# A change to a kernel

A Trainium2 kernel in raw Bass. Each change is traced through the code before it is run; then its result is given, and at the end why.

## The inputs

From the reference program:

~~~python
kernel_name = 'mk_prb_d1_jaxref_r4_9d34b8'
_drawn_inputs = setup_inputs
def setup_inputs(seed: int=0):
    np.random.seed(seed)
    _w = jnp.asarray
    def _L0_attn_setup():
        import jax, jax.numpy as jnp
        import numpy as np
        B, L, C, H, W = (4, 1024, 256, 16, 128)
        D = C // H
        STRIDE = W // 2
        def _local_attention(x, w_qkv, b_qkv, w_out, b_out):
            b, l, c = x.shape
            pad = -l % W
            x = jnp.pad(x, ((0, 0), (0, pad), (0, 0)))
            lp = l + pad
            qkv = (x @ w_qkv + b_qkv).reshape(b, lp, 3, H, D).transpose(2, 0, 3, 1, 4)
            q, k, v = (qkv[0], qkv[1], qkv[2])
            nw = (lp - W) // STRIDE + 1
            idx = jnp.arange(nw)[:, None] * STRIDE + jnp.arange(W)[None, :]
            qw = q[:, :, idx, :]
            kw = k[:, :, idx, :]
            vw = v[:, :, idx, :]
            scores = jnp.einsum('bhnqd,bhnkd->bhnqk', qw, kw) / jnp.sqrt(jnp.float32(D))
            probs = jax.nn.softmax(scores, axis=-1)
            ow = jnp.einsum('bhnqk,bhnkd->bhnqd', probs, vw)
            o = ow.transpose(0, 2, 3, 1, 4).reshape(b, nw * W, c)
            o = o @ w_out + b_out
            return o[:, :l, :]
        key = jax.random.key(seed)
        k0, k1, k2 = jax.random.split(key, 3)
        s = 0.02
        return {'x': jax.random.normal(k0, (B, L, C), jnp.float32), 'w_qkv': jax.random.normal(k1, (C, 3 * C), jnp.float32) * s, 'b_qkv': jnp.zeros((3 * C,), jnp.float32), 'w_out': jax.random.normal(k2, (C, C), jnp.float32) * s, 'b_out': jnp.zeros((C,), jnp.float32)}
    _L0_attn_in = _L0_attn_setup()
    def _L0_ffn_setup():
        import jax, jax.numpy as jnp
        import numpy as np
        TOP_K = 2
        key = jax.random.key(seed)
        k1, k2, k3, k4 = jax.random.split(key, 4)
        B, T, D, H, E = (2, 512, 256, 512, 8)
        x = jax.random.normal(k1, (B, T, D), dtype=jnp.float32)
        w12 = jax.random.normal(k2, (E, 2 * H, D), dtype=jnp.float32) * D ** (-0.5)
        w3 = jax.random.normal(k3, (E, D, H), dtype=jnp.float32) * H ** (-0.5)
        gate_w = jax.random.normal(k4, (E, D), dtype=jnp.float32) * D ** (-0.5)
        return {'x': x, 'w12': w12, 'w3': w3, 'gate_w': gate_w}
    _L0_ffn_in = _L0_ffn_setup()
    _d = {'L0_attn_x': _L0_attn_in['x'], 'L0_attn_w_qkv': _L0_attn_in['w_qkv'], 'L0_attn_b_qkv': _L0_attn_in['b_qkv'], 'L0_attn_w_out': _L0_attn_in['w_out'], 'L0_attn_b_out': _L0_attn_in['b_out'], 'L0_ffn_w12': _L0_ffn_in['w12'], 'L0_ffn_w3': _L0_ffn_in['w3'], 'L0_ffn_gate_w': _L0_ffn_in['gate_w']}
    _x0 = _d['L0_attn_x']
    _d['L0_attn_x'] = jax.random.normal(jax.random.fold_in(jax.random.key(seed), 1), (8, 512, 256), dtype=_x0.dtype)
    del _x0
    return _d
def setup_inputs(seed=0):
    import zlib
    import numpy as np
    out = dict(_drawn_inputs(seed))
    spreads = {'L0_attn_b_qkv': (0.0, 0.285), 'L0_attn_b_out': (0.0, 0.1)}
    factors = {'L0_attn_w_qkv': 7.014}
    for name, (base, spread) in spreads.items():
        noise = np.random.default_rng([zlib.crc32(name.encode()), seed]).standard_normal(out[name].shape)
        drawn = base * np.exp(spread * noise) if base else spread * noise
        out[name] = jnp.asarray(drawn.astype(out[name].dtype))
    for name, factor in factors.items():
        out[name] = (out[name] * factor).astype(out[name].dtype)
    return out
~~~

## The kernel

This version passes the check below. Parts that the changes do not touch are left out, as marked.

~~~python
# ... lines 1 to 4 stand in the diff
F32 = mybir.dt.float32
BF16 = mybir.dt.bfloat16
F32R = mybir.dt.float32r
I32 = mybir.dt.int32
U32 = mybir.dt.uint32
# ... lines 10 to 15 stand in the diff
TB = L // P
NT = B * TB
H, HD = 16, 16
WIN, STRIDE = 128, 64
NWIN = L // WIN
SPAN = STRIDE * (NWIN - 1) + WIN
HH = H // 2
UNITS = 2 * NWIN
HQ = HH // 2
# ... lines 25 to 27 left out
SLOT_TILES = (2 * B * L + E * (P - 1)) // P
XS_TILES = SLOT_TILES + 1
KT = 2 * NT
DUMP_ROW = 2 * B * L
EARLY = 4
LATE = 6
PLACES_POOL = 48
LAST = B - 1
EXTRA = 2
WE = NC_D * 2 * FH + FC * D
EPS = 1e-5
BANK = 512
FAR = -3.0e38
ROUND = 1.5 * 2.0 ** 23
Q_LEVELS = (0, 0, 1, 0, 2, 1)
K_LEVELS = (0, 1, 0, 2, 0, 1)
NLEV = len(Q_LEVELS)
STK = NLEV * HD
BLOCKS = (0, 2, 1, 3)
# ... lines 47 to 72 stand in the diff
def layer(nc, x, wqkv, bqk, bv, wout, bout, gate, wexp, out):
    with ExitStack() as ctx:
        def sb(name, shape, dt=F32):
            return ctx.enter_context(nc.sbuf_tensor(name, shape, dt))
# ... lines 77 to 79 left out
        def sem(name):
            return ctx.enter_context(nc.semaphore(name))
        xn_dram = nc.dram_tensor("xn_scratch", (B * L, D), F32, kind="Internal").ap()
        ys_dram = nc.dram_tensor("ys_scratch", (DUMP_ROW + SLOT_TILES * P, D), F32, kind="Internal").ap()
        pd_dram = nc.dram_tensor("parts_scratch", (B, NPART, 2, H, HD, SPAN), BF16, kind="Internal").ap()
        xt_dram = nc.dram_tensor("xt_scratch", (B, P, NC_D, SPAN), F32, kind="Internal").ap()
        rows_dram = nc.dram_tensor("rows_scratch", (EXTRA * L, D), F32, kind="Internal").ap()
# ... lines 87 to 114 stand in the diff
        REST = WORK[:, at:at + SPAN]
        at += SPAN
        XNT = WORK[:, at:at + NC_D * SPAN].rearrange("p (c t) -> p c t", c=NC_D)
        at += NC_D * SPAN
        PT = WORK[:, at:at + 4 * BANK].rearrange("p (r n) -> p r n", r=4)
        assert at + 4 * BANK <= 4928
        at = 0
        def work(n):
            nonlocal at
            at += n
            assert at <= 4928
            return WORK[:, at - n:at]
# ... lines 127 to 136 stand in the diff
            at += n
            assert at <= E * WE
            v = WALL[:, at - n:at]
            return v if dt == F32 else v.bitcast(dt)
        at = EARLY * WE
# ... lines 142 to 155 left out
        at = LATE * WE
# ... lines 157 to 163 left out
        EJF = temp(XS_TILES)
        CF = temp(E + NINT)
# ... lines 166 to 168 left out
        LANE = CF[:, n:n + P]
        KTI = CF[:, n + P:n + P + KT]
        LANE_OWN = CF[:, n + P + KT:n + P + KT + 1]
        DUMP = CF[:, n + P + KT + 1:n + P + KT + 1 + XS_TILES]
        SLOTF = temp(KT).rearrange("p (k t) -> p k t", k=2)
        TILE, IN_TILE, TMPS = (temp(KT) for _ in range(3))
# ... lines 175 to 186 stand in the diff
        YG = WALL[:, 0:2 * NT * D].rearrange("p (t k d) -> p t k d", k=2, d=D)
        XR = WALL[:, 2 * NT * D:].rearrange("p (t d) -> p t d", d=D)
        PS = ctx.enter_context(nc.psum_tensor("PS", [P, 8 * BANK], F32))
        def bank(k, n=1):
# ... lines 191 to 196 stand in the diff
        FIRST_STEP = NT // 4
        BV_BANK = bank(1)[:, NT * E:NT * E + D]
# ... lines 199 to 203 left out
        consts_in = sem("consts_in")
        consts_made = sem("consts_made")
# ... lines 206 to 210 left out
        values_taken = sem("values_taken")
        temps_done = sem("temps_done")
        xt_out = sem("xt_out")
        xnt_in = sem("xnt_in")
# ... lines 215 to 225 left out
        t_full, t_free = sem("t_full"), sem("t_free")
        w_full, w_free = sem("w_full"), sem("w_free")
        s_full, s_free = sem("s_full"), sem("s_free")
# ... lines 229 to 234 stand in the diff
        parts_out = sem("parts_out")
        stack_in = [[sem(f"stack_in{par}_{half}") for half in range(2)] for par in range(2)]
# ... lines 237 to 239 left out
        y_stored = sem("y_stored")
# ... lines 241 to 250 left out
        rest_in = [sem("rest_in0"), sem("rest_in1")]
        extra_in = [sem("extra_in0"), sem("extra_in1")]
        extra_ready = sem("extra_ready")
        pool_step = sem("pool_step")
# ... lines 255 to 266 stand in the diff
        def low_part(eng, j, k, half):
            weights = weights_of(eng, j, half)
            eng.wait_ge(high_ready[half], j + 1)
            eng.tensor_tensor(out=WS[:, 1 - k, half, 1], in0=weights, in1=WS[:, 1 - k, half, 0].bitcast(F32),
                              op=ALU.subtract).then_inc(low_ready[half], 1)
        @block.sync
        def _(sp):
            xv = x.rearrange("(t p) d -> p t d", p=P)
            for g in range(4):
                sp.dma_start(XN[:, 8 * g:8 * g + 8, :], xv[:, 8 * g:8 * g + 8, :]).then_inc(x_in[g], 16)
            nv = xn_dram.rearrange("(t p) d -> p t d", p=P)
            for g in range(4):
                sp.wait_ge(xn_ready, 8 * g + 8)
# ... lines 280 to 286 stand in the diff
                        sp.wait_ge(parts_ready, nb * 4 + (2 * half + i + 1))
                        for l in range(NPART):
                            sp.dma_start(of(l, blk // 2, half), PARTS[:, l, blk, :]).then_inc(parts_out, 16)
                def back(half):
                    sp.wait_ge(parts_out, nb * PARTS_OUT + (2 if at_once else half + 1) * (PARTS_OUT // 2))
                    for k, stack, levels in ((0, QS, Q_LEVELS), (1, KS, K_LEVELS)):
                        for l in range(NLEV):
                            sp.dma_start(stack[HD * l:HD * l + HD, par, half * HH:(half + 1) * HH],
                                         of(levels[l], k, half).rearrange("(h d) t -> d h t", d=HD)
                                         ).then_inc(stack_in[par][half], 16)
                out_(0)
                if at_once:
                    out_(1)
                back(0)
                if not at_once:
                    out_(1)
                back(1)
            stacks(0, 0, at_once=True)
# ... lines 305 to 339 stand in the diff
            send(LAST)
            sp.wait_ge(out_done, 16 * B)
        @block.gpsimd
        def _(pool):
            made = 0
            def one(ins):
                nonlocal made
                made += 1
                ins.then_inc(consts_made, 1)
                pool.wait_ge(consts_made, made)
# ... lines 350 to 354 left out
            for part in range(2):
                one(pool.affine_select(out=SEL[:], in_=SEL[:], compare_op=ALU.not_equal, fill=1.0, base=-HH * part,
                                       pattern=[[-1, HH], [0, P]], channel_multiplier=1))
            one(pool.memset(ONES, 1.0))
# ... lines 359 to 365 stand in the diff
            one(pool.iota(INTS[:, 0:E], [[-1, E]], base=E, channel_multiplier=0))
# ... lines 367 to 380 left out
            step = Count()
            def link(ins):
                ins.then_inc(pool_step, 1)
                pool.wait_ge(pool_step, step.add())
# ... lines 385 to 427 left out
                pool.wait_ge(y_out[k], 16 * ((SLOT_TILES + 1 - k) // 2))
# ... lines 429 to 438 stand in the diff
            act.sem_inc(probs_ready, 2)
# ... lines 440 to 443 left out
            def take_part(blk, bk, full, n):
                if blk == 0:
                    wait_some(act, parts_out, c["NB"].now() * PARTS_OUT)
# ... lines 447 to 457 left out
            for i in range(NT // 2):
# ... lines 459 to 465 left out
                at = xt_at(2 * i)
# ... lines 467 to 470 left out
                if i == FIRST_STEP:
                    act.wait_ge(consts_in, 80)
                    for n, blk in enumerate(BLOCKS):
                        take_part(blk, FIRST_BANK[blk], first_full, n + 1)
                if i % 2 == 0 and i:
                    src = i // 2 - 1
                    act.wait_ge(tok_free, i)
                    if src:
                        act.dma_start(xt_dram[src], XT[:, :, xt_at(src * TB):xt_at(src * TB) + SPAN]).then_inc(xt_out, 16)
            act.wait_ge(tok_free, NT // 2)
# ... lines 481 to 499 stand in the diff
            def rows_back(b):
# ... lines 501 to 519 stand in the diff
                        act.wait_ge(early_done, 1)
                        act.wait_ge(xt_out, 16 * (B - 1))
                        for e in range(EARLY, LATE):
                            load_expert(e)
                    if first == 1 and u == 4:
# ... lines 525 to 534 stand in the diff
            for stage in range(2):
                if stage == 0:
# ... lines 537 to 553 stand in the diff
                    if used is not None:
# ... lines 555 to 562 left out
                act.wait_ge(probs_ready, c["ST"].now() + 2)
# ... lines 564 to 600 left out
                act.wait_ge(high_ready[1], XS_TILES)
                act.sem_inc(phase_done, 1)
# ... lines 603 to 610 stand in the diff
            def tt(o, a, b, op):
                return dve.tensor_tensor(out=o, in0=a, in1=b, op=op)
            def ts(o, a, s1, s2, op0, op1):
                return dve.tensor_scalar(out=o, in0=a, scalar1=s1, scalar2=s2, op0=op0, op1=op1)
            def red(o, a, op, **kw):
                return dve.tensor_reduce(out=o, in_=a, axis=AX_X, op=op, **kw)
# ... lines 617 to 623 left out
            def variance(g):
                lo, hi = 8 * g, 8 * g + 8
# ... lines 626 to 644 left out
            def normalise(g):
                lo, hi = 8 * g, 8 * g + 8
# ... lines 647 to 652 left out
                link(tt(rs, rs, tmp, ALU.mult))
# ... lines 654 to 659 stand in the diff
                    variance(g + 1)
                normalise(g)
            dve.wait_ge(consts_made, CONSTS)
            link(dve.tensor_copy(REV, CF[:, 0:E]))
            dve.wait_ge(consts_in, 80)
            for k in range(NC_D):
                dve.tensor_copy(BVB[:, k, :], BV[:, k:k + 1].to_broadcast([P, P])).then_inc(bv_ready, 1)
            def split(n, first=False):
                blk = BLOCKS[n]
                wait_some(dve, parts_ready, c["QK"].now())
                dve.wait_ge(part0_ready, c["QK"].add())
                dve.wait_ge(*((first_full, n + 1) if first else (w_full, c["W"].add())))
                bk = FIRST_BANK[blk] if first else W_BANK
                rest = dve.scalar_tensor_tensor(out=REST, in0=bk[:, 0:SPAN], scalar=BQK[:, blk:blk + 1],
# ... lines 674 to 676 left out
                else:
                    rest.then_inc(w_free, 1)
                    dve.wait_ge(w_free, c["W"].now() + 1)
                link(dve.tensor_copy(PARTS[:, 1, blk, :], REST))
# ... lines 681 to 688 stand in the diff
                    link(red(most, scores, ALU.max))
# ... lines 690 to 699 left out
                tt(MASK[:, ts_, :], oh1, oh2, ALU.add).then_inc(mask_ready, 1)
                tt(PA[:, ts_], M2[:, ts_], M1[:, ts_], ALU.subtract).then_inc(gap_ready, 1)
            for n in range(4):
                split(n, True)
# ... lines 704 to 711 stand in the diff
            dve.wait_ge(ranks_full, 1)
# ... lines 713 to 725 left out
            link(tt(EXC, INC, TOT, ALU.subtract))
# ... lines 727 to 739 stand in the diff
            link(tt(CMP, inc[:, :, NT - 1:NT].to_broadcast([P, E, NT]), TH.unsqueeze(1).to_broadcast([P, E, NT]),
# ... lines 741 to 745 left out
            dve.sem_inc(bases_ready, 1)
# ... lines 747 to 761 stand in the diff
                total = row(t, XR)
# ... lines 763 to 766 left out
            def project(rest, b, n):
                if rest is not None:
                    total = row(b * TB + n, XR)
                    link(tt(total, total, BOUT[:], ALU.add))
                    weigh(b * TB + n)
                    dve.wait_ge(r_full, c["R"].add())
                    tt(row(b * TB + n), R_BANK[:, 0:D], total, ALU.add).then_inc(r_free, 1)
                else:
                    dve.wait_ge(r_full, c["R"].add())
                    tt(row(b * TB + n), R_BANK[:, 0:D], BOUT[:], ALU.add).then_inc(r_free, 1)
# ... lines 777 to 782 left out
            def tags(q):
# ... lines 784 to 787 left out
                tt(TAG[:, s, 0, :], hit, wide(KTI[:, s], XS_TILES), ALU.mult).then_inc(tags_made, 1)
                ts(TAG[:, s, 1, :], hit, LANE_OWN, None, ALU.mult, ALU.bypass).then_inc(tags_made, 1)
# ... lines 790 to 796 stand in the diff
                link(dve.tensor_copy(MAP.rearrange("p v j -> p (v j)"), MAP_BANK))
                dve.sem_inc(map_taken, 1)
                hi, lo = MAP[:, 0, :], MAP[:, 1, :]
                link(dve.scalar_tensor_tensor(out=MA, in0=hi, scalar=float(P), in1=lo, op0=ALU.mult, op1=ALU.add))
                link(ts(MB, hi, 0.0, float(P), ALU.is_gt, ALU.mult))
# ... lines 802 to 829 stand in the diff
                        if u == 3:
                            dve.wait_ge(tiles_ready, 2)
                        tags(u - 3)
                    if first == 1 and u < 2:
                        tags(5 + u)
# ... lines 835 to 865 stand in the diff
                def hidden(j, k):
                    dve.wait_ge(tanh_ready, j + 1)
                    dve.scalar_tensor_tensor(out=HID[:, k, :], in0=HID[:, k, :], scalar=1.0, in1=bank(2 * k),
                                             op0=ALU.add, op1=ALU.mult).then_inc(g_done, 1)
                    dve.wait_ge(g_done, j + 3)
                    dve.wait_ge(h2_full, j + 1)
                    tt(HID[:, k, :], HID[:, k, :], bank(2 * k + 1), ALU.mult).then_inc(hid_done, 1)
# ... lines 873 to 889 left out
                dve.wait_ge(low_ready[1], XS_TILES)
                dve.sem_inc(phase_done, 1)
# ... lines 892 to 898 stand in the diff
                for ch in range(NC_D):
# ... lines 900 to 906 left out
            pe.wait_ge(consts_made, 2)
# ... lines 908 to 950 left out
            mm(bank(0)[:, NT * E:2 * NT * E], ONES, MASK.rearrange("p t e -> p (t e)")).then_inc(ranks_full, 1)
            def scores(par, u):
                n, half = u // 2, u % 2
                wait_some(pe, s_free, c["S"].now())
# ... lines 955 to 959 left out
                c["S"].add()
# ... lines 961 to 967 stand in the diff
                w = slice(n * STRIDE, n * STRIDE + WIN)
                pe.wait_ge(t_free, c["T"].now())
                for q in range(2):
                    pe.wait_ge(probs_ready, c["ST"].now() + 1)
# ... lines 972 to 978 left out
            def weighted(u, behind):
                n, half = u // 2, u % 2
                if half == 0:
# ... lines 982 to 1003 stand in the diff
                last.then_inc(r_full, 1)
                c["R"].add()
# ... lines 1006 to 1017 stand in the diff
                for q in range(8):
                    pe.wait_ge(tags_made, 2 * q + 2)
                    for s in range(q * PIECE, (q + 1) * PIECE):
# ... lines 1021 to 1030 stand in the diff
                        if u < 4:
                            queries_keys(BLOCKS[u])
                        else:
                            values(u - 4)
                    if u in (1, UNITS - 1):
                        weighted(u - 1, 2)
                    if not (last and u == UNITS - 1):
                        shift_row()
                    if 1 < u < UNITS - 1:
                        weighted(u - 1, 2)
# ... lines 1041 to 1049 stand in the diff
                    if first == 1 and u == 2:
# ... lines 1051 to 1075 stand in the diff
                pe.wait_ge(t_free, c["T"].now())
                pe.wait_ge(w_free, c["W"].now() + 1)
                pe.wait_ge(s_free, c["S"].now())
                pe.wait_ge(probs_ready, c["ST"].now() + 2)
# ... lines 1080 to 1106 left out
                def down(j, at):
                    pe.wait_ge(ht_free, j + 2)
                    pe.wait_ge(ys_ready, j + 1)
                    for f in range(FC):
                        last = mm(bank(7)[:, 0:D], HTS[:, f, :],
                                  WALL[:, bass.ds(at + 2 * NC_D * FH + f * D, D)], f == 0, f == FC - 1)
                    last.then_inc(y_full, 1)
# ... lines 1114 to 1120 left out
                with pe.Fori(0, SLOT_TILES // 2) as i:
                    for k in range(2):
                        j = 2 * i + k
                        up(j + 1, 1 - k, 0)
                        at = expert(j)
# ... lines 1126 to 1137 left out
def kernel(**inputs):
    import numpy as np
    import concourse.bacc as bacc
    from concourse.bass_utils import run_bass_kernel_spmd
# ... lines 1142 to 1155 stand in the diff
    }
    arrays = {f"in_{k}": np.ascontiguousarray(v) for k, v in arrays.items()}
# ... lines 1158 to 1164 left out
~~~

## The check

Each version is built for the chip and then run in the instruction-level simulator with its race detector on. The run must end, and the outputs must be finite and agree with the reference within bounds. A version can fail by a data race, a semaphore race, a deadlock, NaN or inf, wrong values, a read of memory that it has not written, or a refusal by the build. The simulator fills memory that was never written with NaN and refuses most reads of bytes that still belong to an earlier tile.

## Change 1, to the kernel above

~~~diff
--- before.py
+++ after.py
@@ -1,4 +1,4 @@
-from contextlib import ExitStack, contextmanager
+from contextlib import ExitStack
 from functools import partial
 import concourse.bass as bass
 from concourse import mybir
@@ -10,6 +10,7 @@
 ALU = mybir.AluOpType
 ACT = mybir.ActivationFunctionType
 AX_X = mybir.AxisListType.X
+AX_XY = mybir.AxisListType.XY
 P = 128
 B, L, D = 8, 512, 256
 NC_D = D // P
@@ -47,26 +48,17 @@
 CHUNKS = 4
 NPART = 3
 PARTS_OUT = 4 * NPART * 16
-MID_PAIRS = (B - 4) // 2
+GROUP = 32
+PLACES_A = 36
+SWAP = [(i + HD) % GROUP for i in range(GROUP)]
 class Count:
-    def __init__(self, start=0, per=0):
-        self.base, self.n, self.per = start, 0, per
+    def __init__(self, start=0):
+        self.n = start
     def add(self, k=1):
         self.n += k
-        return self.base + self.n
+        return self.n
     def now(self, less=0):
-        return self.base + (self.n - less)
-@contextmanager
-def loop(eng, times, *counts):
-    starts = [c.now() for c in counts]
-    with eng.Fori(0, times) as i:
-        for c, s in zip(counts, starts):
-            c.base, c.n = i * c.per + s, 0
-        yield i
-        for c in counts:
-            assert c.n == c.per, (c.n, c.per)
-    for c, s in zip(counts, starts):
-        c.base, c.n = s + times * c.per, 0
+        return self.n - less
 def wait_some(eng, sem, value):
     if not (isinstance(value, int) and value == 0):
         eng.wait_ge(sem, value)
@@ -87,28 +79,26 @@
         WS = shared("WS", [P, 2, 2, 2, NC_D, FH], F32R)
         XN = sb("XN", [P, NT, D])
         WALL = sb("WALL", [P, E * WE])
-        QS = sb("QS", [STK, 2, H, SPAN], BF16)
+        QALL = sb("QS", [P, 2, H, SPAN], BF16)
+        QS = QALL[0:STK]
+        EJ = QALL[STK:STK + 1, 0, 0, 0:2 * XS_TILES].bitcast(I32)
         KS = sb("KS", [STK, 2, H, SPAN], BF16)
         XTS = shared("XTS", [P, 2, 2, NC_D, P], F32R)
         WORK = sb("WORK", [P, 4928])
-        VW = sb("VW", [P, NWIN, H, HD + 1])
+        VW = sb("VW", [P, NWIN, HH, 3 * HD])
         WQKV = sb("WQKV", [P, NC_D, 3 * D])
         WOUT = sb("WOUT", [P, NC_D, D])
         BOUT = sb("BOUT", [P, D])
-        BQK = sb("BQK", [P, 4])
         IDF = sb("IDF", [P, P])
         IDB = sb("IDB", [P, P], BF16)
         SEL = sb("SEL", [STK, HH, P], BF16)
-        OSB = sb("OSB", [P, H, HD])
+        SIDE = sb("SIDE", [P, D])
         OTS = sb("OTS", [P, NC_D, P])
-        MNEG = sb("MNEG", [P, HH])
-        MH = sb("MH", [P, STK], BF16)
+        SMALL = sb("SMALL", [P, 4 + HH + 2])
+        BQK, MNEG, LOW, HIGH = (SMALL[:, a:b] for a, b in ((0, 4), (4, 4 + HH), (4 + HH, 5 + HH), (5 + HH, 6 + HH)))
+        MH = sb("MH", [P, 2 * HH], BF16)
         NEGM = sb("NEGM", [STK, 2, P], BF16)
-        RDEN = sb("RDEN", [P, H])
         PW = sb("PW", [P, 2, NT])
-        GIDX = sb("GIDX", [P, XS_TILES], U32)
-        SIDX = sb("SIDX", [P, XS_TILES], U32)
-        EJ = sb("EJ", [1, XS_TILES], I32)
         nq = 4 * SPAN // 2
         PARTS = WORK[:, 0:NPART * nq].bitcast(BF16).rearrange("p (l k t) -> p l k t", l=NPART, k=4)
         at = NPART * nq
@@ -127,10 +117,12 @@
         work(4 * D)
         XS = work(2 * D).rearrange("p (b n) -> p b n", b=2)
         HTS = work(FH).rearrange("p (c n) -> p c n", c=FC)
+        GIDX = work(XS_TILES).bitcast(U32)
+        SIDX = work(XS_TILES).bitcast(U32)
         assert at <= NPART * nq + SPAN
         at = NPART * nq + 3 * SPAN + 2 * BANK
         HID = work(2 * FH).rearrange("p (b n) -> p b n", b=2)
-        YS = (OSB[:].rearrange("p h d -> p (h d)"), OTS[:].rearrange("p c n -> p (c n)"))
+        YS = (SIDE[:], OTS[:].rearrange("p c n -> p (c n)"))
         at = 0
         def temp(n, dt=F32):
             nonlocal at
@@ -175,12 +167,17 @@
         HIT = CMPJ.rearrange("p j e -> p (j e)").bitcast(BF16).rearrange("p (s j) -> p s j", j=XS_TILES)
         flat = XN[:].rearrange("p t d -> p (t d)")
         TAG = flat[:, 4 * D:22 * D].bitcast(BF16).rearrange("p (s v j) -> p s v j", v=2, j=XS_TILES)
-        PLACE_A = flat[:, 22 * D:32 * D].bitcast(BF16).rearrange("p (s m) -> p s m", m=P)
-        PLACE_B = temp((KT - 40) * P // 2, BF16).rearrange("p (s m) -> p s m", m=P)
+        PLACE_A = flat[:, 22 * D:31 * D].bitcast(BF16).rearrange("p (s m) -> p s m", m=P)
+        DENS = flat[:, 31 * D:32 * D]
+        PLACE_B = temp((KT - PLACES_A) * P // 2, BF16).rearrange("p (s m) -> p s m", m=P)
         MAP = temp(2 * XS_TILES).rearrange("p (v j) -> p v j", v=2)
         MA, MB = temp(XS_TILES), temp(XS_TILES)
         def place(s):
-            return PLACE_A[:, s, :] if s < 40 else PLACE_B[:, s - 40, :]
+            return PLACE_A[:, s, :] if s < PLACES_A else PLACE_B[:, s - PLACES_A, :]
+        def values_of(n):
+            return VW[:, n].rearrange("p h (k d) -> p k h d", k=3)[:, 0:3:2]
+        def values_in(bk):
+            return bk.rearrange("p (k h d) -> p k h d", k=2, d=HD)
         def xt_at(t):
             return ((0 if t < TB else 1 + (t // TB - 1) % 2) * TB + t % TB) * P
         assert 2 * NT * D + NT * D == E * WE
@@ -191,6 +188,7 @@
             return PS[:, k * BANK:(k + n) * BANK]
         S_BANKS = bank(0, 2)
         ST_BANK = (bank(2), bank(3))
+        O_FIRST, O_SECOND = bank(4)[:, 0:D], bank(4)[:, D:2 * D]
         O_BANK, T_BANK, W_BANK, R_BANK = bank(4), bank(5), bank(6), bank(7)
         TOK_BANK = (bank(5), bank(6))
         FIRST_BANK = (bank(2), bank(3), bank(4), bank(7))
@@ -229,6 +227,8 @@
         mh_ready = sem("mh_ready")
         st_full, probs_ready = sem("st_full"), sem("probs_ready")
         o_full, o_free = sem("o_full"), sem("o_free")
+        sides_ready, turned_ready = sem("sides_ready"), sem("turned_ready")
+        masks_made = sem("masks_made")
         r_full, r_free = sem("r_full"), sem("r_free")
         part0_ready = sem("part0_ready")
         parts_ready = sem("parts_ready")
@@ -255,12 +255,9 @@
         out_done = sem("out_done")
         dve_step = sem("dve_step")
         block = ctx.enter_context(nc.Block())
-        def pair_counts():
-            return dict(T=Count(0, 2 * (UNITS + NWIN)), W=Count(0, 2 * 8), S=Count(0, 2 * UNITS),
-                        ST=Count(0, 4 * UNITS), O=Count(0, 2 * NWIN), R=Count(0, 2 * NWIN),
-                        NB=Count(0, 2), QK=Count(0, 8))
+        def counts():
+            return {k: Count() for k in ("T", "W", "S", "ST", "O", "R", "NB", "QK")}
         CONSTS = 22
-        PAIR_STEPS = 2 * (UNITS + NWIN + 4 + 3 * NWIN)
         def weights_of(eng, j, half):
             at = eng.value_load(EJ[0:1, bass.ds(j, 1)], min_val=0, max_val=E - 1) * WE
             return WALL[:, bass.ds(at, 2 * NC_D * FH)].rearrange("p (c h n) -> p c h n", c=NC_D, h=2)[:, :, half, :]
@@ -280,7 +277,7 @@
                 sp.dma_start(nv[:, 8 * g:8 * g + 8, :], XN[:, 8 * g:8 * g + 8, :]).then_inc(xn_out, 16)
             def stacks(nb, par, at_once=False):
                 def of(l, k, half):
-                    return pd_dram[bass.ds(nb, 1), l, k, half * HH:(half + 1) * HH].rearrange("o h d t -> (o h d) t")
+                    return pd_dram[nb, l, k, half * HH:(half + 1) * HH].rearrange("h d t -> (h d) t")
                 def out_(half):
                     for i in range(2):
                         blk = BLOCKS[2 * half + i]
@@ -305,35 +302,38 @@
             def load_tokens(b, first=False):
                 if not first:
                     sp.wait_ge(w_full, b * 8)
-                sp.dma_start(XNT, xt_dram[bass.ds(b + 1, 1)].rearrange("o p c t -> (o p) c t")).then_inc(xnt_in, 16)
+                sp.dma_start(XNT, xt_dram[b + 1]).then_inc(xnt_in, 16)
             sp.wait_ge(xt_out, 16 * (B - 1))
             load_tokens(0, True)
             sp.wait_ge(first_full, 4 + NWIN)
             rv = rows_dram.rearrange("(t p) d -> p t d", p=P)
             ov = out.rearrange("(t p) d -> p t d", p=P)
-            def begin(b, par):
-                sp.wait_ge(r_free, b * NWIN + 1)
-                stacks(b + 1, 1 - par)
+            def begin(b):
+                if b:
+                    sp.wait_ge(probs_ready, 2 * UNITS * b + 2)
+                stacks(b + 1, (b + 1) % 2)
             def send(b):
                 sp.wait_ge(r_free, b * NWIN + (NWIN + 1))
-                t = bass.ds(b * TB, TB)
+                t = slice(b * TB, (b + 1) * TB)
                 sp.dma_start(ov[:, t, :], XN[:, t, :]).then_inc(out_done, 16)
-            for b in range(EXTRA):
-                begin(b, b % 2)
-                load_tokens(b + 1)
+            def keep(b):
                 sp.wait_ge(r_free, (b + 1) * NWIN + 1)
                 t = slice(b * TB, (b + 1) * TB)
                 sp.dma_start(rv[:, t, :], XN[:, t, :]).then_inc(rows_out, 16)
+            begin(0)
+            load_tokens(1)
+            begin(1)
+            keep(0)
+            load_tokens(2)
+            keep(1)
             sp.wait_ge(rows_out, 16 * EXTRA)
-            with sp.Fori(0, MID_PAIRS) as i:
-                for par in range(2):
-                    b = 2 * i + (EXTRA + par)
-                    begin(b, par)
+            for b in range(EXTRA, LAST):
+                begin(b)
+                if b > EXTRA:
+                    send(b - 1)
+                if b < LAST - 1:
                     load_tokens(b + 1)
-                    send(b)
-            b = LAST - 1
-            begin(b, 0)
-            send(b)
+            send(LAST - 1)
             for k in range(EXTRA):
                 sp.wait_ge(extra_ready, (k + 1) * TB)
                 sp.dma_start(ov[:, k * TB:(k + 1) * TB, :], XR[:, k * TB:(k + 1) * TB, :]).then_inc(out_done, 16)
@@ -359,7 +359,7 @@
             one(pool.affine_select(out=BEFORE, in_=ONES, compare_op=ALU.is_gt, fill=0.0, base=0,
                                    pattern=[[1, P]], channel_multiplier=-1))
             one(pool.memset(VW[:], 1.0))
-            one(pool.memset(MH[:], 0.0))
+            one(pool.memset(NEGM[:], 0.0))
             one(pool.memset(ONE8, 1.0))
             one(pool.memset(RMASK, 1.0))
             one(pool.memset(RMASK.rearrange("p (e t) -> p e t", e=E)[:, :, 0:1], 0.0))
@@ -429,10 +429,10 @@
             pool.sem_inc(y_stored, 1)
         @block.scalar
         def _(act):
-            c = pair_counts()
+            c = counts()
             act.dma_start(GW, gate).then_inc(gate_in, 16)
             act.dma_start(WQKV[:], wqkv).then_inc(consts_in, 16)
-            act.dma_start(BQK[:], bqk).then_inc(consts_in, 16)
+            act.dma_start(BQK, bqk).then_inc(consts_in, 16)
             act.dma_start(BV, bv).then_inc(consts_in, 16)
             act.dma_start(WOUT[:], wout).then_inc(consts_in, 16)
             act.dma_start(BOUT[:], bout).then_inc(consts_in, 16)
@@ -481,19 +481,21 @@
             act.dma_start(xt_dram[B - 1], XT[:, :, xt_at((B - 1) * TB):xt_at((B - 1) * TB) + SPAN]).then_inc(xt_out, 16)
             act.wait_ge(gap_ready, 2)
             act.activation(E2, PA, ACT.Exp).then_inc(e2_ready, 1)
-            c["T"].add(1)
+            act.wait_ge(masks_made, 2)
             def exps(u, q):
                 act.wait_ge(st_full, c["ST"].add())
                 act.activation(PT[:, 2 * (u % 2) + q, :], ST_BANK[q], ACT.Exp, scale=SCALE).then_inc(probs_ready, 1)
-            def take_turned():
-                act.wait_ge(t_full, c["T"].add())
-                act.activation(OTS[:], T_BANK[:, 0:D].rearrange("p (c n) -> p c n", c=NC_D), ACT.Copy
-                               ).then_inc(t_free, 1)
+            def sides():
+                n = c["O"].add()
+                act.wait_ge(o_full, n)
+                wait_some(act, turned_ready, n - 1)
+                act.activation(SIDE[:], O_SECOND, ACT.Copy, scale=HIGH).then_inc(sides_ready, 1)
+                act.activation(DENS, O_FIRST, ACT.Copy, scale=HIGH).then_inc(sides_ready, 1)
             xv = x.rearrange("(t p) d -> p t d", p=P)
             rv = rows_dram.rearrange("(t p) d -> p t d", p=P)
             yv = ys_dram[0:DUMP_ROW].rearrange("(k t p) d -> p t k d", k=2, p=P)
             def rest(b, done):
-                t = bass.ds(b * TB, TB)
+                t = slice(b * TB, (b + 1) * TB)
                 act.dma_start(XR[:, t, :], xv[:, t, :]).then_inc(done, 16)
                 for k in range(2):
                     act.dma_start(YG[:, t, k, :], yv[:, t, k, :]).then_inc(done, 16)
@@ -501,19 +503,21 @@
                 t = slice(b * TB, (b + 1) * TB)
                 act.dma_start(XN[:, t, :], rv[:, t, :]).then_inc(extra_in[b], 16)
                 rest(b, extra_in[b])
-            def batch(first=None, last=False):
+            def batch(first=None, again=False, last=False):
                 for u in range(UNITS):
-                    if u % 2 == 1 and u > 1:
-                        take_turned()
+                    if again and u == 1:
+                        act.wait_ge(y_stored, 1)
+                        for b in (EXTRA, EXTRA + 1):
+                            rest(b, rest_in[b % 2])
                     if u > 0:
                         exps(u, 1)
-                    if not (last and u == UNITS - 1):
-                        c["T"].add(1)
                     if not last:
                         if u < 4:
                             take_part(BLOCKS[u], W_BANK, w_full, c["W"].add())
                         else:
                             c["W"].add(1)
+                    if u in (2, 4, 6):
+                        sides()
                     if u < UNITS - 1:
                         exps(u + 1, 0)
                     if first == 0 and u == 0:
@@ -525,10 +529,9 @@
                         act.wait_ge(map_done, 1)
                         for e in range(LATE, E):
                             load_expert(e)
+                sides()
                 if not last:
                     exps(0, 0)
-                take_turned()
-                if not last:
                     exps(0, 1)
             exps(0, 0)
             exps(0, 1)
@@ -537,17 +540,12 @@
                     for b in range(EXTRA):
                         batch(first=b)
                 else:
-                    act.wait_ge(y_stored, 1)
-                    rest(EXTRA, rest_in[0])
-                    with loop(act, MID_PAIRS, c["T"], c["W"], c["ST"], c["NB"]) as i:
-                        for par in range(2):
-                            rest(2 * i + (EXTRA + 1 + par), rest_in[1 - par])
-                            batch()
-                    rest(LAST, rest_in[1])
-                    rows_back(0)
-                    batch()
-                    rows_back(1)
-                    batch(last=True)
+                    for b in range(EXTRA, B):
+                        if EXTRA < b < LAST:
+                            rest(b + 1, rest_in[(b + 1) % 2])
+                        if b >= LAST - 1:
+                            rows_back(b - (LAST - 1))
+                        batch(again=b == EXTRA, last=b == LAST)
                     break
                 def high_part(j, k, half, used=None):
                     weights = weights_of(act, j, half)
@@ -603,8 +601,8 @@
                 act.wait_ge(phase_done, 3)
         @block.vector
         def _(dve):
-            c = pair_counts()
-            step = Count(0, 0)
+            c = counts()
+            step = Count()
             def link(ins):
                 ins.then_inc(dve_step, 1)
                 dve.wait_ge(dve_step, step.add())
@@ -654,6 +652,10 @@
                 for t in range(lo, hi):
                     ts(XN[:, t, :], XN[:, t, :], MEAN[:, t:t + 1], RS[:, t:t + 1], ALU.subtract, ALU.mult
                        ).then_inc(xn_ready, 1)
+            dve.wait_ge(consts_made, 2)
+            spread = IDF[:].rearrange("p (g k d) -> p k g d", k=2, d=HD)
+            for k, mask in enumerate((LOW, HIGH)):
+                dve.tensor_reduce(out=mask, in_=spread[:, k], axis=AX_XY, op=ALU.add).then_inc(masks_made, 1)
             variance(0)
             for g in range(4):
                 if g < 3:
@@ -681,8 +683,7 @@
                 tt(PARTS[:, 2, blk, :], REST, PARTS[:, 1, blk, :], ALU.subtract).then_inc(parts_ready, 1)
             def take_values(n):
                 dve.wait_ge(w_full, c["W"].add())
-                dve.tensor_copy(VW[:, n, :, 0:HD], W_BANK[:, 0:D].rearrange("p (h d) -> p h d", d=HD)
-                                ).then_inc(w_free, 1)
+                dve.tensor_copy(values_of(n), values_in(W_BANK[:, 0:D])).then_inc(w_free, 1)
             def route(half):
                 ts_ = slice(half * HALF, (half + 1) * HALF)
                 def top(scores, most, one_hot):
@@ -704,8 +705,8 @@
             route(0)
             route(1)
             dve.wait_ge(first_full, 4 + NWIN)
-            for n in range(0, NWIN, 2):
-                dve.tensor_copy(VW[:, n:n + 2, :, 0:HD], TOK_BANK[n // 2].rearrange("p (n h d) -> p n h d", n=2, d=HD)
+            for n in range(NWIN):
+                dve.tensor_copy(values_of(n), values_in(TOK_BANK[n // 2][:, (n % 2) * D:(n % 2 + 1) * D])
                                 ).then_inc(values_taken, 1)
             dve.wait_ge(bv_full, 1)
             link(tt(BOUT[:], BOUT[:], BV_BANK, ALU.add))
@@ -727,13 +728,13 @@
             def take_max():
                 wait_some(dve, mh_ready, c["S"].now())
                 dve.wait_ge(s_full, c["S"].add())
-                red(MNEG[:], S_BANKS.rearrange("p (h k) -> p h k", k=WIN), ALU.max, negate=True).then_inc(s_free, 1)
+                red(MNEG, S_BANKS.rearrange("p (h k) -> p h k", k=WIN), ALU.max, negate=True).then_inc(s_free, 1)
                 dve.wait_ge(s_free, c["S"].now())
-                link(dve.tensor_copy(MH[:, 0:HH], MNEG[:]))
-                tt(MH[:, HH:2 * HH], MNEG[:], MH[:, 0:HH], ALU.subtract).then_inc(mh_ready, 1)
+                link(dve.tensor_copy(MH[:, 0:HH], MNEG))
+                tt(MH[:, HH:2 * HH], MNEG, MH[:, 0:HH], ALU.subtract).then_inc(mh_ready, 1)
             def take_negm(k):
                 dve.wait_ge(t_full, c["T"].add())
-                dve.tensor_copy(NEGM[:, k, :], T_BANK[0:STK, 0:P // 2].bitcast(BF16)).then_inc(t_free, 1)
+                dve.tensor_copy(NEGM[0:2 * HH, k, :], T_BANK[0:2 * HH, 0:P // 2].bitcast(BF16)).then_inc(t_free, 1)
             take_max()
             take_negm(0)
             take_max()
@@ -747,15 +748,19 @@
             link(tt(CMPJ, INCT.unsqueeze(1).to_broadcast([P, XS_TILES, E]), wide(JI), ALU.is_le))
             link(red(EJF, CMPJ, ALU.add))
             link(ts(EJF, EJF, float(E - 1), None, ALU.min, ALU.bypass))
-            link(dve.tensor_copy(EJ[:], EJF[0:1, :]))
+            link(dve.tensor_copy(EJ, EJF[0:1, :]))
             dve.sem_inc(temps_done, 1)
             def norm():
-                dve.wait_ge(o_free, c["O"].now() + 1)
-                dve.wait_ge(o_full, c["O"].add())
-                o = O_BANK[:, 0:H * (HD + 1)].rearrange("p (h d) -> p h d", d=HD + 1)
-                link(dve.reciprocal(out=RDEN[:], in_=o[:, :, HD]))
-                tt(OSB[:], o[:, :, 0:HD], RDEN[:].unsqueeze(2).to_broadcast([P, H, HD]), ALU.mult
-                   ).then_inc(o_free, 1)
+                n = c["O"].add()
+                dve.wait_ge(sides_ready, 2 * n)
+                link(dve.scalar_tensor_tensor(out=SIDE[:], in0=O_FIRST, scalar=LOW, in1=SIDE[:],
+                                              op0=ALU.mult, op1=ALU.add))
+                dve.scalar_tensor_tensor(out=DENS, in0=O_SECOND, scalar=LOW, in1=DENS,
+                                         op0=ALU.mult, op1=ALU.add).then_inc(o_free, 1)
+                dve.wait_ge(o_free, n + 1)
+                link(dve.stream_shuffle(DENS, DENS, SWAP))
+                link(dve.reciprocal(out=DENS, in_=DENS))
+                tt(OTS[:].rearrange("p c n -> p (c n)"), SIDE[:], DENS, ALU.mult).then_inc(turned_ready, 1)
             def row(t, of=XN):
                 return of[:, bass.ds(t, 1), :].rearrange("p o d -> p (o d)")
             def weigh(t):
@@ -790,7 +795,7 @@
                 if q:
                     dve.wait_ge(tags_made, 2 * q)
             def places():
-                tt(PLACE_B[:, PLACES_POOL - 40:, :], LANE.unsqueeze(1).to_broadcast([P, KT - PLACES_POOL, P]),
+                tt(PLACE_B[:, PLACES_POOL - PLACES_A:, :], LANE.unsqueeze(1).to_broadcast([P, KT - PLACES_POOL, P]),
                    wide(IN_TILE[:, PLACES_POOL:], P), ALU.is_equal).then_inc(places_made, KT - PLACES_POOL)
             def take_map():
                 dve.wait_ge(map_full, 1)
@@ -802,28 +807,30 @@
                 link(tt(MA, MA, MB, ALU.subtract))
                 link(ts(MB, hi, float(NT), float(B * L), ALU.is_gt, ALU.mult))
                 link(tt(MB, MA, MB, ALU.subtract))
-                link(dve.tensor_copy(GIDX[:], MB))
-                link(dve.scalar_tensor_tensor(out=MB, in0=hi, scalar=0.0, in1=DUMP, op0=ALU.is_equal, op1=ALU.mult))
-                link(tt(MB, MA, MB, ALU.add))
-                link(dve.tensor_copy(SIDX[:], MB))
+                link(dve.scalar_tensor_tensor(out=MAP[:, 1, :], in0=hi, scalar=0.0, in1=DUMP, op0=ALU.is_equal,
+                                              op1=ALU.mult))
+                link(tt(MA, MA, MAP[:, 1, :], ALU.add))
+            def finish_map():
+                link(dve.tensor_copy(GIDX, MB))
+                link(dve.tensor_copy(SIDX, MA))
                 dve.sem_inc(map_done, 1)
-            def batch(b, par, first=None, rest=None, last=False):
+            def ends(b):
+                return b in (EXTRA - 1, LAST)
+            def batch(b, first=None, rest=None):
+                last = b == LAST
+                pending = b and not ends(b - 1)
                 for u in range(UNITS):
-                    if u % 2 == 1 and u > 1:
-                        c["T"].add(1)
-                    if rest is not None and u == 2:
+                    if b == EXTRA and u == 0:
                         dve.wait_ge(y_stored, 1)
                     if not (last and u == UNITS - 1):
                         take_negm((u + 1) % 2)
                     if not last:
                         if u < 4:
                             split(u)
-                        elif u < 6:
+                        elif u < 7:
                             take_values(u - 4)
-                    if u in (2, 4, 6):
+                    if u in (2, 4, 6) or (u == 0 and pending):
                         norm()
-                    if u == 6 and not last:
-                        take_values(2)
                     if not (last and u >= UNITS - 2):
                         take_max()
                     if first == 0 and u >= 3:
@@ -835,31 +842,31 @@
                         (places if u == 0 else partial(tags, 7))()
                     if first == 1 and u == 2:
                         take_map()
+                    if first == 1 and u == 3:
+                        finish_map()
                     if u == 3:
                         dve.wait_ge(xn_out, 64)
                         if rest is not None:
-                            dve.wait_ge(rest_in[par], rest)
+                            dve.wait_ge(rest_in[b % 2], rest)
+                    if u == 1 and pending:
+                        project(rest, b - 1, NWIN - 1)
                     if u % 2 == 1 and u > 1:
                         project(rest, b, u // 2 - 1)
                     if last:
                         extra(u)
-                norm()
                 if not last:
+                    dve.wait_ge(o_full, NWIN * (b + 1))
                     take_values(3)
-                c["T"].add(1)
-                project(rest, b, NWIN - 1)
+                if ends(b):
+                    norm()
+                    project(rest, b, NWIN - 1)
             for stage in range(2):
                 if stage == 0:
                     for b in range(EXTRA):
-                        batch(b, b % 2, first=b)
+                        batch(b, first=b)
                 else:
-                    step.per = PAIR_STEPS
-                    with loop(dve, MID_PAIRS, step, c["T"], c["W"], c["S"], c["O"], c["R"], c["QK"]) as i:
-                        for par in range(2):
-                            batch(2 * i + (EXTRA + par), par, rest=48 * i + 48)
-                    step.per = 0
-                    batch(LAST - 1, 0, rest=48 * MID_PAIRS + 48)
-                    batch(LAST, 1, rest=48 * MID_PAIRS + 48, last=True)
+                    for b in range(EXTRA, B):
+                        batch(b, rest=48 * (b // 2))
                     break
                 low_part(dve, 0, 0, 0)
                 dve.wait_ge(r_free, c["R"].now() + 1)
@@ -892,7 +899,7 @@
                 dve.wait_ge(phase_done, 3)
         @block.tensor
         def _(pe):
-            c = pair_counts()
+            c = counts()
             def mm(o, a, b, start=True, stop=True):
                 return pe.matmul(o, a, b, start=start, stop=stop)
             def project_block(o, blk, xt, full):
@@ -961,7 +968,7 @@
             def shift_row():
                 pe.wait_ge(mh_ready, c["S"].now())
                 wait_some(pe, t_free, c["T"].now())
-                pe.transpose(T_BANK[0:STK, 0:P // 2].bitcast(BF16), MH[:], IDB[:]).then_inc(t_full, 1)
+                pe.transpose(T_BANK[0:2 * HH, 0:P // 2].bitcast(BF16), MH[:], IDB[:]).then_inc(t_full, 1)
                 c["T"].add()
             def shifted(par, u):
                 n, half = u // 2, u % 2
@@ -982,22 +989,15 @@
                     pe.wait_ge(o_free, c["O"].now() + 1)
                 pe.wait_ge(probs_ready, c["ST"].now() + 2 - behind)
                 for h in range(HH):
-                    hh = half * HH + h
-                    last = mm(O_BANK[:, hh * (HD + 1):(hh + 1) * (HD + 1)],
-                              PT[:, 2 * (u % 2) + h // HQ, (h % HQ) * WIN:(h % HQ + 1) * WIN], VW[:, n, hh, :])
+                    group, chunk = h % HQ, h // HQ
+                    at = half * D + chunk * P
+                    last = mm(O_BANK[group * GROUP:(group + 1) * GROUP, at:at + P], VW[:, n, h, half * HD:half * HD + 2 * HD],
+                              PT[:, 2 * (u % 2) + chunk, group * WIN:(group + 1) * WIN])
                 if half:
                     last.then_inc(o_full, 1)
                     c["O"].add()
-            def turn():
-                pe.wait_ge(o_free, c["O"].now() + 1)
-                pe.wait_ge(t_free, c["T"].now())
-                for ch in range(NC_D):
-                    last = pe.transpose(T_BANK[:, ch * P:(ch + 1) * P],
-                                        OSB[:].rearrange("p h d -> p (h d)")[:, ch * P:(ch + 1) * P], IDF[:])
-                last.then_inc(t_full, 1)
-                c["T"].add()
-            def project(tfree):
-                pe.wait_ge(t_free, tfree)
+            def project():
+                pe.wait_ge(turned_ready, c["R"].now() + 1)
                 pe.wait_ge(r_free, c["R"].now() + 1)
                 for ch in range(NC_D):
                     last = mm(R_BANK[:, 0:D], OTS[:, ch, :], WOUT[:, ch, :], ch == 0, ch == NC_D - 1)
@@ -1006,12 +1006,11 @@
             for half in range(2):
                 pe.wait_ge(stack_in[0][half], 2 * NLEV * 16)
             pe.wait_ge(ranks_taken, 1)
-            pe.wait_ge(values_taken, NWIN // 2)
+            pe.wait_ge(values_taken, NWIN)
             scores(0, 0)
             shift_row()
             scores(0, 1)
             shifted(0, 0)
-            loads = Count(2 * NLEV * 16, 2 * NLEV * 16)
             def slot_map():
                 pe.wait_ge(r_free, c["R"].now() + 1)
                 pe.wait_ge(places_made, KT)
@@ -1021,10 +1020,9 @@
                         last = mm(MAP_BANK, place(s), TAG[:, s, :, :].rearrange("p v j -> p (v j)"),
                                   s == 0, s == KT - 1)
                 last.then_inc(map_full, 1)
-            def batch(b, par, first=None, last=False):
+            def batch(b, first=None):
+                par, last, ends = b % 2, b == LAST, b in (EXTRA - 1, LAST)
                 for u in range(UNITS):
-                    if u % 2 == 1 and u > 1:
-                        turn()
                     if not last:
                         if u == 0:
                             pe.wait_ge(xnt_in, b * 16 + 16)
@@ -1041,9 +1039,7 @@
                     if u < UNITS - 2:
                         scores(par, u + 2)
                     elif not last:
-                        if u == UNITS - 2 and par == 1:
-                            loads.add(2 * NLEV * 16)
-                        pe.wait_ge(stack_in[1 - par][u - (UNITS - 2)], loads.now())
+                        pe.wait_ge(stack_in[1 - par][u - (UNITS - 2)], 2 * NLEV * 16 * ((b + 1) // 2 + 1))
                         scores(1 - par, u + 2 - UNITS)
                     if u < UNITS - 1:
                         shifted(par, u + 1)
@@ -1051,25 +1047,20 @@
                         slot_map()
                     if first == 1 and u == 3:
                         pe.wait_ge(map_taken, 1)
-                    if u % 2 == 1 and u > 1:
-                        project(c["T"].now(0 if last and u == UNITS - 1 else 1))
+                    if u % 2 == 1 and (u > 1 or (b and b != EXTRA)):
+                        project()
                 weighted(UNITS - 1, 0)
                 if not last:
                     shifted(1 - par, 0)
-                turn()
-                project(c["T"].now())
+                if ends:
+                    project()
             for stage in range(2):
                 if stage == 0:
                     for b in range(EXTRA):
-                        batch(b, b % 2, first=b)
-                        if b % 2 == 1:
-                            loads.base, loads.n = loads.now(), 0
+                        batch(b, first=b)
                 else:
-                    with loop(pe, MID_PAIRS, c["T"], c["W"], c["S"], c["ST"], c["O"], c["R"], loads) as i:
-                        for par in range(2):
-                            batch(2 * i + (EXTRA + par), par)
-                    batch(LAST - 1, 0)
-                    batch(LAST, 1, last=True)
+                    for b in range(EXTRA, B):
+                        batch(b)
                     break
                 pe.wait_ge(r_full, c["R"].now())
                 pe.wait_ge(o_free, c["O"].now() + 1)
@@ -1142,14 +1133,15 @@
     x, w_qkv, b_qkv, w_out, b_out, w12, w3, gate_w = (np.asarray(inputs[n]) for n in _NAMES)
     def down(w):
         return w.reshape(-1, P, w.shape[-1]).transpose(1, 0, 2).reshape(P, -1)
+    order, turn = (2, NC_D, HQ, HD, D), (1, 2, 0, 3, 4)
     w12_t = w12.transpose(0, 2, 1).reshape(E, NC_D, P, 2 * FH).transpose(2, 0, 1, 3).reshape(P, E, -1)
     w3_t = w3.transpose(0, 2, 1).reshape(E, FC, P, D).transpose(2, 0, 1, 3).reshape(P, E, -1)
     arrays = {
         "x": x.reshape(B * L, D),
         "wqkv": down(w_qkv),
         "bqk": b_qkv[:2 * D].reshape(4, P).T,
-        "bv": b_qkv[2 * D:].reshape(NC_D, P).T,
-        "wout": down(w_out),
+        "bv": b_qkv[2 * D:].reshape(order[:-1]).transpose(turn[:-1]).reshape(NC_D, P).T,
+        "wout": down(w_out.reshape(order).transpose(turn).reshape(D, D)),
         "bout": np.broadcast_to(b_out, (P, D)),
         "gate": down(gate_w.T),
         "wexp": np.concatenate([w12_t, w3_t], axis=2).reshape(P, E * WE),
~~~

### Trace

1. The hunks in order:
 - Imports and constants: `loop` goes and `Count` becomes plain; `AX_XY`, `GROUP`, `PLACES_A`, `SWAP` arrive.
 - Buffers: `EJ` moves to partition 96 of `QALL`. `VW` becomes [P, 4, 8, 48]. `OSB` gives way to `SIDE`, and `BQK`, `MNEG`, `LOW`, `HIGH` share `SMALL`. `MH` shrinks to 16 columns, and `GIDX`/`SIDX` move into `WORK`. `PLACE_A` shrinks, and `DENS` takes XN tile 31.
 - Bank 4 splits into `O_FIRST`/`O_SECOND`. New semaphores are `sides_ready`, `turned_ready`, `masks_made`.
 - SP: loops unrolled, `begin` waits on `probs_ready`, `keep` split out.
 - Pool: memset of `NEGM` replaces `MH`.
 - ACT: `sides()` replaces `take_turned`, and the batches are unrolled.
 - DVE: masks, new `norm`, `finish_map`, reordered batch body.
 - PE: `weighted` gives a transposed output, `turn` goes, `project` waits on `turned_ready`.
 - Host: `bv` and `wout` permuted.

2. Layout of the values. `values_of(n)` fills k = 0 and k = 2 of each 48-wide head slot, and k = 1 keeps the ones from `memset(VW[:], 1.0)`. For half 0 the slice 0:32 is values then ones; for half 1 the slice 16:48 is ones then values. Head k*8+h comes from column k*128+h*16, as `values_in` reads it. The 32 output rows land at partition 32*group, columns half*256 + chunk*128, inside bank 4.

3. Does the sum reassemble? `LOW` sums identity columns with k = 0, so it is 1 on the lower 16 of each 32 partitions. `SIDE` becomes the values of both halves, while `DENS` has second denominators low and first high. `SWAP` exchanges the 16-row halves. Row (group, k, d) in chunk ch is head k*8+ch*4+group; host `turn` (1,2,0,3) orders `wout` and `bv` as (chunk, group, k, d). These agree.

4. `NEGM` rows 16 to 95 are zeroed by Pool, and DVE waits for `CONSTS` before writing rows 0:16. `MH` is fully written, so nothing unset is read.

5. `GIDX` in `WORK`: 1024 + 512 + 512 puts it at 2048:2120 and `SIDX` at 2120:2192, inside `REST` (1920:2240). `finish_map` runs at batch 1, u = 3, after `split(3)`. The next `REST` write is in batch 2, behind `dve.wait_ge(y_stored, 1)`. That overlay is closed.

6. `begin(b)` waits for `16*b + 2`. Two increments come from `act.sem_inc(probs_ready, 2)` and 16 from each earlier batch, so every score reading the stack parity about to be overwritten has finished.

7. `SIDE`, `OTS` and bank 4 hand over in a chain. ACT waits `o_full` n and `turned_ready` n-1; DVE waits `sides_ready` 2n, so the two do not read bank 4 together. PE waits for `o_free`. `OTS` is rewritten only after DVE's previous `project` waited for `r_full`. No fault there.

8. `DENS` shares XN tile 31, which SP copies to `xn_dram` under `xn_out`. Who waits before ACT's first write at batch 0, u = 2? DVE's `dve.wait_ge(xn_out, 64)` stands at u = 3, after `norm` at u = 2. The printed ACT lines wait on `o_full`, whose chain passes later SP transfers (`stack_in`). The Trainium skill's DMA page says completion is not FIFO per issuing engine; whether these prove the copy done is not worked out here. The left-out lines could hold another wait, so this stays a possible race.

9. Values order. The old DVE body ran `norm()` at u = 6 and only then `take_values(2)`. The new one has `elif u < 7: take_values(u - 4)` before `if u in (2, 4, 6) ...: norm()`. What orders the write of VW[:, n] behind its last reader?
 - u = 4: VW[:, 0] is read by units 0 and 1. PE runs `weighted(1, 2)` at u = 2, ahead of `values(0)` at u = 4. `w_full` from u = 4 covers it.
 - u = 5: VW[:, 1] is read by units 2 and 3. `weighted(3, 2)` runs at PE u = 4, ahead of `values(1)`. Covered.
 - u = 6: VW[:, 2] is read by units 4 and 5. At u = 6 PE issues `values(2)` first, then `shift_row()`, then `if 1 < u < UNITS - 1: weighted(u - 1, 2)`, which is `weighted(5, 2)`. Its n is 2, so it reads VW[:, 2, h, 16:48] after the `w_full` that frees DVE.

10. Can another wait close it? At u = 6 DVE first runs `take_negm(1)`, which waits `t_full` for PE's `shift_row` of the same u; that too is issued before `weighted(5, 2)`. `take_values(2)` then waits only for `w_full`, now already met, and issues `dve.tensor_copy(values_of(n), values_in(W_BANK[:, 0:D]))` into VW[:, 2]. On PE's side `weighted(5, 2)` has half = 1, so it skips `o_free`, and its `probs_ready` comes from ACT. Neither engine waits for the other.

11. The old order closed this. The third `norm()` waited `o_full` 3, which `weighted(5)` posts on its last matmul. The new third `norm` stands after the copy. At u = 7 the author put `dve.wait_ge(o_full, NWIN * (b + 1))` before `take_values(3)`; no such line protects index 2. The left-out part of `weighted` cannot order a DVE instruction that waits only on semaphores posted earlier, unless PE itself waited there for `w_free`. That would hand unit 5 the next batch's values instead.

12. In batch 0 at u = 6 this copy overwrites k = 2 of VW[:, 2], the heads unit 5 multiplies, with batch 1's values. The access recurs in every batch but the last. The architecture page of the Trainium skill calls unsynchronised concurrent access to the same memory a real hazard, and the race detector sees an unordered DVE write and PE read.

13. Weighing: the `DENS` overlap is possible; the VW[:, 2] write against `weighted(5, 2)` is unordered on printed lines on every schedule. Values might also go wrong, but the detector should report first. Forecast: a data race.

Verdict before the run: it fails with a data race (chance of passing: 4 in 100).

### Result

The version failed with a data race.

~~~text
RaceCondition: Single-core race (core 0)
WRITE(VW) without proper synchronization with prior op READ(VW) which is PE instruction #391, but this WRITE is only synchronized with PE instructions through #390.
Prior Instruction I-4612 :  PE Matmult wait:S[probs_ready]>=14 out=[dt.float32@PS_set+2304:[[4096, 32], [1, 128]]] in=[dt.float32@WORK_set+3904:[[4928, 128], [1, 128]], dt.float32@VW_set+784:[[1536, 128], [1, 32]]] start_tensor_calc=True stop_tensor_calc=True tile_size=(128, 32) tile_position=(0, 0) 
Current Instruction I-2515 : DVE TensorCopy wait:S[w_full]>=7 out=[dt.float32@VW_set+768:[[1536, 128], [32, 2], [48, 8], [1, 16]]] in=[dt.float32@PS_set+3072:[[4096, 128], [1, 256]]]  update:S[w_free]++1
~~~

## Trying a fix

Steps 9 to 12 found it: DVE I-2515, waiting w_full>=7, writes VW from 768 while PE #391, weighted(5, 2), reads VW+784. The index-2 copy must follow the third norm(). Step 8's `DENS` overlap also lacks a printed wait of ACT on `xn_out`, so ACT gets one.

~~~diff
--- before.py
+++ after.py
@@ -483,4 +483,5 @@
             act.activation(E2, PA, ACT.Exp).then_inc(e2_ready, 1)
             act.wait_ge(masks_made, 2)
+            act.wait_ge(xn_out, 64)
             def exps(u, q):
                 act.wait_ge(st_full, c["ST"].add())
@@ -828,8 +829,10 @@
                         if u < 4:
                             split(u)
-                        elif u < 7:
+                        elif u < 6:
                             take_values(u - 4)
                     if u in (2, 4, 6) or (u == 0 and pending):
                         norm()
+                    if u == 6 and not last:
+                        take_values(2)
                     if not (last and u >= UNITS - 2):
                         take_max()
~~~

The third norm() waits sides_ready, which ACT posts after o_full from weighted(5, 2), so the copy follows its reader. PE posts that o_full before values(3) needs w_free, so no cycle forms, and the W counts stay. The four early SP stores alone fill xn_out to 64. A second fault behind the first, in the new overlays or the left-out expert phase, remains the main risk. A pass is likelier than not. Chance of passing: 77 in 100.

The patched version passed the check.

The patch cures the `VW` fault: the run, in the simulator and not on a chip, confirms that the copy now follows `weighted(5, 2)`. It gives up issuing that copy ahead of the third `norm()`; both run on DVE. The added `act.wait_ge(xn_out, 64)` was not tested alone, so the pass does not show that it was needed. A direct wait for `o_full` before `take_values(2)`, as for index 3, should order the copy as well (not run).

## Why change 1 failed

The rule is that an engine may overwrite a buffer that another engine reads only when a wait, direct or through a chain of engines, orders the write after the last read of the old contents. It comes from the message and from the Trainium skill's architecture page, which calls unsynchronised access to the same memory a real hazard: unit 5 could multiply by the next batch's values (not run). Before the change, `dve.wait_ge(o_full, c["O"].add())` in the third `norm()` stood ahead of `take_values(2)`.

The trace in hindsight. The forecast was right, and steps 9 to 12 decided it. Two details of step 11 are off. It places `dve.wait_ge(o_full, NWIN * (b + 1))` at u = 7, but that line and `take_values(3)` stand after the loop over u. It also speaks of a left-out part of `weighted`, but the kernel and the diff together print it whole: for half 1 its only wait is `probs_ready`. Step 8 left the `DENS` overlap open. The failing run did not report it, and the patched version adds a wait there.

To carry over. When a rewrite moves a buffer overwrite ahead of a call that used to wait for the buffer's last reader, check, unit by unit, that the semaphore now waited for is posted by that reader, by a later compute instruction or drain of the reader's engine, or by an engine that has itself waited for such a post.
